# A change to a kernel

A Trainium2 kernel in raw Bass. Each change is traced through the code before it is run; then its result is given, and at the end why.

## The inputs

From the reference program:

~~~python
kernel_name = 'mk_metaformer_d1_conv_nchw128_348d61'
_drawn_inputs = setup_inputs
def setup_inputs(seed: int = 0):
    np.random.seed(seed)
    _w = jnp.asarray
    def _rec_inputs():
        import jax
        import jax.numpy as jnp
        _gk = jax.random.key(seed)
        x = -0.000125 + 0.9999 * jax.random.normal(jax.random.fold_in(_gk, 1), (16, 128, 128, 128), jnp.float32)
        return x
    x = _rec_inputs()
    def _L0_conv_setup():
        import jax, jax.numpy as jnp
        import numpy as np
        HEADS = 4
        DIM_HEAD = 32
        DIM = 128
        HIDDEN = HEADS * DIM_HEAD
        key = jax.random.key(seed)
        k1, k2, k3, k4 = jax.random.split(key, 4)
        b, c, h, w = (16, DIM, 128, 128)
        x = jax.random.normal(k1, (b, c, h, w), dtype=jnp.float32)
        w_qkv = jax.random.normal(k2, (HIDDEN * 3, DIM), dtype=jnp.float32) * (1.0 / np.sqrt(DIM))
        w_out = jax.random.normal(k3, (DIM, HIDDEN), dtype=jnp.float32) * (1.0 / np.sqrt(HIDDEN))
        b_out = jax.random.normal(k4, (DIM,), dtype=jnp.float32) * 0.01
        g = jnp.ones((DIM,), dtype=jnp.float32)
        return {'x': x, 'w_qkv': w_qkv, 'w_out': w_out, 'b_out': b_out, 'g': g}
    _L0_conv_all = _L0_conv_setup()
    _L0_conv_in = {k: v for k, v in _L0_conv_all.items() if k in ('w_qkv', 'w_out', 'b_out', 'g', )}
    del _L0_conv_all
    def _L0_ffn_setup():
        import jax, jax.numpy as jnp
        import numpy as np
        BN_EPS = 1e-05
        key = jax.random.key(seed)
        k1, k2, k3 = jax.random.split(key, 3)
        B, T, I, H = (64, 2048, 128, 128)
        x = jax.random.normal(k1, (B, T, I), dtype=jnp.float32)
        W = jax.random.normal(k2, (H, I), dtype=jnp.float32) * (1.0 / np.sqrt(I))
        V = jnp.linalg.qr(jax.random.normal(k3, (H, H), dtype=jnp.float32))[0]
        gamma = jnp.ones((H,), dtype=jnp.float32)
        beta = jnp.zeros((H,), dtype=jnp.float32)
        return {'x': x, 'W': W, 'V': V, 'gamma': gamma, 'beta': beta}
    _L0_ffn_all = _L0_ffn_setup()
    _L0_ffn_in = {k: v for k, v in _L0_ffn_all.items() if k in ('W', 'V', 'gamma', 'beta', )}
    del _L0_ffn_all
    return {
        "x": x,
        "L0_conv_w_qkv": _L0_conv_in["w_qkv"],
        "L0_conv_w_out": _L0_conv_in["w_out"],
        "L0_conv_b_out": _L0_conv_in["b_out"],
        "L0_conv_g": _L0_conv_in["g"],
        "L0_ffn_W": _L0_ffn_in["W"],
        "L0_ffn_V": _L0_ffn_in["V"],
        "L0_ffn_gamma": _L0_ffn_in["gamma"],
        "L0_ffn_beta": _L0_ffn_in["beta"],
    }
def setup_inputs(seed=0):
    import zlib
    import numpy as np
    out = dict(_drawn_inputs(seed))
    spreads = {'L0_conv_g': (1.0, 0.2), 'L0_ffn_gamma': (1.0, 0.6), 'L0_ffn_beta': (0.0, 0.556)}
    factors = {'L0_conv_w_qkv': 8.0, 'L0_conv_w_out': 8.0}
    for name, (base, spread) in spreads.items():
        noise = np.random.default_rng([zlib.crc32(name.encode()), seed]).standard_normal(out[name].shape)
        drawn = base * np.exp(spread * noise) if base else spread * noise
        out[name] = jnp.asarray(drawn.astype(out[name].dtype))
    for name, factor in factors.items():
        out[name] = (out[name] * factor).astype(out[name].dtype)
    return out
~~~

## The kernel

This version passes the check below. Parts that the changes do not touch are left out, as marked.

~~~python
import numpy as np
import concourse.bass as bass
from concourse import mybir
from contextlib import ExitStack
F32 = mybir.dt.float32
I32 = mybir.dt.int32
ALU = mybir.AluOpType
ACT = mybir.ActivationFunctionType
AX = mybir.AxisListType.X
C = 128
HEADS = 4
DH = C // HEADS
CH = 512
TL = CH // 128
SEG = 1024
SG = 4
ST = CH // SG
# ... lines 18 to 27 left out
def build(nc, x, w_qkv, w_out, b_out, g, W, V, gamma, beta, out):
    B, _, N = x.shape
    NC = N // CH
    J = N // SEG
    NB = SEG // T
    COLS = B * J
    CC = COLS // 2
    XP = 1
    IPM = SEG // ST
    TOK = B * N
    assert J % SG == 0 and IPM % 4 == 0 and ST % T == 0 and SG % XP == 0 and NB % 2 == 0 and CC * GS <= 512
    assert WARM <= NG // 2
    assert B % 2 == 0 and ST == 2 * T and NB % 4 == 0
    assert WARM % 2 == 0 and CC % Q == 0 and CC == C and C == 4 * Q and XP == 1
# ... lines 42 to 47 stand in the diff
            return ctx.enter_context(nc.semaphore(name))
        def sb(name, shape, dt=F32, stack=ctx):
            return stack.enter_context(nc.sbuf_tensor(name, shape, dt))
        bank = [ctx.enter_context(nc.psum_tensor(f"bank{i}", [C, 512], F32)) for i in range(8)]
        ident = sb("ident", [C, C])
        VT = sb("VT", [C, C])
        WzT = sb("WzT", [C, C])
        zbias = sb("zbias", [C, 1])
        r_all = sb("r_all", [C, TOK // C])
        r_t = [sb(f"r_t{p}", [C, COLS // Q, T]) for p in range(2)]
        y = [sb(f"y{c}", [C, RING, GS, CC]) for c in range(2)]
        y_start = [sb(f"y_start{c}", [C, CC]) for c in range(2)]
        n_sweeps = sb("n_sweeps", [1, 1], I32)
        w_in, ident_ok = sem("w_in"), sem("ident_ok")
# ... lines 62 to 71 stand in the diff
            sem(s) for s in ("img_init", "img_rz", "gs_sb", "gT_ps", "gT_sb", "ctx_ps", "ctx_sb", "m_ps", "m_sb"))
        x2_in = [sem(f"x2_in{i}") for i in range(4)]
        q_in = [sem(f"q_in{i}") for i in range(4)]
        o_ps, o_sq, o_sum, o_var, o_rstd, o_nrm, on_ps, x1_sb, x1T_ps, s_bn, s_mv, s_var, s_rstd, gram_ps, s_kept, thT_sb = (
            sem(s) for s in ("o_ps", "o_sq", "o_sum", "o_var", "o_rstd", "o_nrm", "on_ps", "x1_sb", "x1T_ps", "s_bn", "s_mv", "s_var",
                             "s_rstd", "gram_ps", "s_kept", "thT_sb"))
        W_mid, qkv_mid = sem("W_mid"), sem("qkv_mid")
        x1_st = [sem(f"x1_st{i}") for i in range(4)]
        r_perm, rT_ps, rT_sb, r_st = (sem(s) for s in ("r_perm", "rT_ps", "rT_sb", "r_st"))
        bn_c, bn_ps, bn_var, bn_veps, bn_rstd, bn_w, bn_wps, bn_done = (
            sem(s) for s in ("bn_c", "bn_ps", "bn_var", "bn_veps", "bn_rstd", "bn_w", "bn_wps", "bn_done"))
        settled = {e.engine: sem(f"settled_{n}") for n, e in (("sp", nc.sync), ("pool", nc.gpsimd), ("dve", nc.vector))}
        r_in = [sem(f"r_in{p}") for p in range(2)]
        x1_in = [[sem(f"x1_in{c}{p}") for p in range(2)] for c in range(2)]
        out_st = [[sem(f"out_st{c}{p}") for p in range(2)] for c in range(2)]
        start_ok = [sem(f"start_ok{c}") for c in range(2)]
        r_wide = [sem(f"r_wide{c}") for c in range(2)]
        th_ok = [sem(f"th_ok{c}") for c in range(2)]
        z_done = [sem(f"z_done{c}") for c in range(2)]
        pre_ps = [sem(f"pre_ps{c}") for c in range(2)]
        y_sb = [sem(f"y_sb{c}") for c in range(2)]
        slot_free = [sem(f"slot_free{c}") for c in range(2)]
        a = ExitStack()
        def sa(name, shape, dt=F32):
            return sb(name, shape, dt, a)
# ... lines 97 to 103 left out
        WoT = sa("WoT", [C, C])
        bias_rows = sa("bias_rows", [C, C])
        WT = sa("WT", [C, C])
        head_mask = sa("head_mask", [C, C])
        tmp = sa("tmp", [C, C])
        small = sa("small", [C, 16])
        cert_row = sa("cert_row", [1, 4])
        minus_half = sa("minus_half", [C, TL])
        veps = sa("veps", [C, 3, TL])
        zeros = sa("zeros", [C, 2 * (C + 1)])
        rP = sa("rP", [C, 2, IPM, CC])
        rT = sa("rT", [C, 2, SEG])
        cov = sa("cov", [C, C + 1])
        Wz = sa("Wz", [C, C])
# ... lines 118 to 127 stand in the diff
        alpha = sa("alpha", [C, 4])
        Gs = sa("Gs", [C, C])
        GT = sa("GT", [C, C])
        ctxT = sa("ctxT", [C, C])
        MT = sa("MT", [C, C])
        ek = sa("ek", [C, 2, CH])
        ekT = sa("ekT", [C, 2, CH])
        q_mx = sa("q_mx", [C, TL * HEADS])
        qs = sa("qs", [C, 4, CH])
        q_sum = sa("q_sum", [C, TL * HEADS])
        q_inv = sa("q_inv", [C, 2, TL * HEADS])
        qhT = sa("qhT", [C, 2, CH])
        q_image = sa("q_image", [C, N])
        x2in = sa("x2in", [C, 4, CH])
        qin = sa("qin", [C, 4, CH])
        sq = sa("sq", [C, 2, CH])
        ssq = sa("ssq", [C, 2, TL])
        orstd = sa("orstd", [C, 2, TL])
        onT = sa("onT", [C, 2, CH])
        s6 = sa("s6", [C, TL, 6])
        smv = sa("smv", [C, 2, TL, 2])
        srstd = sa("srstd", [C, 2, TL])
        thT = sa("thT", [C, 2, TL, C + 1])
# ... lines 151 to 157 stand in the diff
        class Step:
            def __init__(self, b, s, k=None, last=B):
                self.b, self.s, self.k, self.last = b, s, k, last
            def has(self, lag):
                if not isinstance(self.b, int):
                    assert 2 * NC + self.s >= lag
                    return True
                n, end = self.b * NC + self.s - lag, (B if lag < NC else self.last) * NC
                if self.k is not None:
                    assert (0 <= n) == (0 <= n + NC - 1 - self.s) and (n < end) == (n + NC - 1 - self.s < end)
                return 0 <= n < end
            def upto(self, lag):
                return self.b * NC + (0 if self.k is None else self.k * 4) + self.s - lag + 1
            def slot(self, lag, ring):
                return (self.s - lag) % ring
            def in_slot(self, lag, ring):
                return self.b * (NC // ring) + (0 if self.k is None else self.k * (4 // ring)) + (self.s - lag) // ring + 1
# ... lines 175 to 183 left out
            def has(self, lag):
                if self.k is not None:
                    assert lag <= self.s < self.s + NC - HEAD
                return 0 <= self.s - lag < NC
# ... lines 188 to 210 left out
        r_banks = [[bank[3], bank[4]], [bank[6], bank[7]]]
# ... lines 212 to 222 left out
        z_b = [[bank[1], bank[2]], [bank[3], bank[4]]]
        r_b = [[bank[5], bank[0]], [bank[6], bank[7]]]
# ... lines 225 to 233 left out
        def scan_dma(sp):
# ... lines 235 to 240 left out
            with sp.Fori(0, sweeps) as w:
                start, turns = w * SWEEP + WARM, w * (NB // 2)
                def loads_r(blk, p, used):
                    if used is not None:
                        for c in range(2):
                            sp.wait_ge(th_ok[c], used)
                            settle(sp)
                    load_r(blk, p)
                def reload(c, blk, p, stored):
                    sp.wait_ge(out_st[c][p], stored * 16 * (B // 2))
                    settle(sp)
                    load_x1(sp, c, blk, p)
                def store(c, p, until, lo, hi, n, between=None):
                    sp.wait_ge(slot_free[c], w * SWEEP + RING + until)
                    settle(sp)
# ... lines 256 to 289 left out
                for p in range(2):
                    sp.wait_ge(out_st[0][p], (turns + NB // 2) * 16 * (B // 2))
                    settle(sp)
                    sp.wait_ge(out_st[1][p], ((late_stored + NB // 2 + 1) if p == 0 else (turns + NB // 2)) * 16 * (B // 2))
                    settle(sp)
# ... lines 295 to 344 left out
        def scan_vector(dve):
            def block_steps(group, p, loaded, first, ahead, skip=0):
                n = NG - skip
                def widen(g, c):
# ... lines 349 to 353 left out
                    dve.transpose(r_b[c][g % 2][:], r_t[q][:, c * (CC // Q):(c + 1) * (CC // Q), h * GS:(h + 1) * GS]
                                  .rearrange("p i u -> p u i").unsqueeze(3).to_broadcast([C, GS, CC // Q, Q])).then_inc(r_wide[c], 1)
                def scale(g, c):
# ... lines 357 to 365 left out
                    dve.tensor_tensor(th_t[c][:, g % 2], x1_t[c][tile][:, :, h * GS:(h + 1) * GS].rearrange("p q u -> p u q"),
                                      r_b[c][g % 2][:].rearrange("p (u q) -> p u q", u=GS), ALU.mult).then_inc(th_ok[c], 1)
                def turn(g, c):
# ... lines 369 to 372 left out
                    scale(g, c)
# ... lines 374 to 417 left out
        def _(sp):
# ... lines 419 to 425 left out
            sp.dma_start(b_rows[:], b_out.partition_broadcast(C)).then_inc(w_in, 16)
# ... lines 427 to 429 left out
            def load_a1(b, c):
                sp.dma_start(xin[:, c % 4, :].rearrange("c (s n) -> c s n", n=ST), chunk(b, c)).then_inc(x_in[c % 4], 16)
            def load_x2(b, c):
                sp.dma_start(x2in[:, c % 4, :].rearrange("c (s n) -> c s n", n=ST), chunk(b, c)).then_inc(x2_in[c % 4], 16)
            def load_q(c):
                sp.dma_start(qin[:, c % 4, :], q_image[:, c * CH:(c + 1) * CH]).then_inc(q_in[c % 4], 16)
            def store_x1(half, b, c):
                cols = bass.ds(b * J + (SG * (c // IPM) - half * CC), SG)
                src = x1o[:, c % 4, :].rearrange("c (s n) -> c s n", n=ST)
                blk, done = c % IPM * 2, x1_st[c % 4]
                if half == 0:
                    for k in range(2):
                        sp.dma_start(x1_s[0][blk + k, :, cols, :], src[:, :, k * T:(k + 1) * T]).then_inc(done, 16)
                    sp.sem_inc(done, 16)
                else:
                    sp.dma_start(x1_s[1][blk, :, cols, T // 2:T], src[:, :, 0:T // 2]).then_inc(done, 16)
                    sp.dma_start(x1_s[1][blk + 1, :, cols, :], src[:, :, T // 2:T // 2 + T]).then_inc(done, 16)
                    sp.dma_start(x1_s[1][(blk + 2) % NB, :, cols, 0:T // 2], src[:, :, T // 2 + T:ST]).then_inc(done, 16)
            def of(b, s):
                return (b + s // NC, s % NC)
# ... lines 450 to 458 stand in the diff
                        if S.has(A2):
# ... lines 460 to 471 stand in the diff
            with sp.Fori(2, B // 2 + 1) as b:
                image(b, NC, (0, 0))
            image(B // 2 + 1, NC, (0, 1))
            with sp.Fori(B // 2 + 2, B - 1) as b:
                image(b, NC, (1, 1))
            image(B - 1, NC, (1, 1))
            image(B, NC, (1, 1))
            image(B + 1, TAIL, (1, 1))
            for u in range(4):
                sp.wait_ge(x1_st[u], B * (NC // 4) * 48)
            sp.wait_ge(gram_ps, B * NC)
            load_x1(sp, 0, NB - 1, 1)
            load_x1(sp, 1, 0, 0)
# ... lines 485 to 487 left out
        def _(pe):
# ... lines 489 to 492 left out
            for i, s in enumerate(srcs):
                pe.transpose(bank[1][:, i * C:(i + 1) * C], s, ident[:]).then_inc(wT_ps, 1)
            pe.wait_ge(W_mid, 1)
            for i, s in enumerate([W_in[:], V_in[:]]):
                pe.transpose(bank[2][:, i * C:(i + 1) * C], s, ident[:]).then_inc(wT_ps, 1)
            pe.wait_ge(wT_sb, 6)
            pe.matmul(bank[3][:, 0:C], VT[:], VT[:], start=True, stop=True).then_inc(wT_ps, 1)
            pe.wait_ge(cert, 1)
            pe.transpose(bank[3][0:1, C:2 * C], small[:, 0:1], ident[:]).then_inc(wT_ps, 1)
            pe.matmul(bank[0][:, 0:2 * (C + 1)], zeros[:, 0:C], zeros[:], start=True, stop=False, skip_group_check=True)
            pe.wait_ge(setup, 1)
            def tile(t):
                return slice(t * C, (t + 1) * C)
            def step(S):
                if S.has(0):
                    pe.wait_ge(x_in[S.slot(0, 4)], 16 * S.in_slot(0, 4))
                    if S.has(1):
                        pe.wait_ge(xT_sb, S.upto(1))
                    for t in range(TL):
                        i = pe.transpose(xT_b[:, tile(t)], xin[:, S.slot(0, 4), tile(t)], ident[:])
                    i.then_inc(xT_ps, 1)
                if S.has(A2):
                    pe.wait_ge(q_in[S.slot(A2, 4)], 16 * S.in_slot(A2, 4))
                    if S.at(D):
                        pe.wait_ge(m_sb, S.b)
                    if S.has(A2 + 1):
                        pe.wait_ge(o_nrm, S.upto(A2 + 1))
                    for t in range(TL):
                        i = pe.matmul(o_b[:, tile(t)], qin[:, S.slot(A2, 4), tile(t)], MT[:], start=True, stop=True)
                    i.then_inc(o_ps, 1)
                if S.has(A2 + 1):
                    pe.wait_ge(o_nrm, S.upto(A2 + 1))
                    if S.has(5):
                        pe.wait_ge(qh_sb, S.upto(5))
                    for t in range(TL):
                        i = pe.transpose(oq_b[:, tile(t)], onT[:, S.slot(A2 + 1, 2), tile(t)], ident[:])
# ... lines 529 to 545 stand in the diff
                    if S.has(3):
                        pe.wait_ge(ek_sb, S.upto(3))
                    pe.matmul(k_b[:], WkT[:], xh[:, S.slot(2, 2), :], start=True, stop=True).then_inc(k_ps, 1)
                    if S.has(3):
                        pe.wait_ge(q_sub, S.upto(3))
                    if S.at(4):
                        pe.wait_ge(gT_sb, S.b)
                    if S.at(5):
                        pe.wait_ge(ctx_sb, S.b)
                    if S.at(6):
                        pe.wait_ge(m_sb, S.b)
                    for t in range(TL):
                        i = pe.matmul(q_b[:, tile(t)], xh[:, S.slot(2, 2), tile(t)], WqT[:], start=True, stop=True)
                    i.then_inc(q_ps, 1)
                if S.has(4):
                    pe.wait_ge(q_nrm, S.upto(4))
                    if S.has(A2 + 1):
                        pe.wait_ge(x1_sb, S.upto(A2 + 1))
                    for t in range(TL):
                        i = pe.transpose(oq_b[:, tile(t)], qhT[:, S.slot(4, 2), tile(t)], ident[:])
                    i.then_inc(qh_ps, 1)
                if S.has(A2 + 2):
                    pe.wait_ge(x1_sb, S.upto(A2 + 2))
                    if S.has(A2 + 3):
                        pe.wait_ge(thT_sb, S.upto(A2 + 3))
                    for t in range(TL):
                        i = pe.transpose(x1T_b[:, tile(t)], x1o[:, S.slot(A2 + 2, 4), tile(t)], ident[:])
                    i.then_inc(x1T_ps, 1)
                if S.has(A2 + 4):
                    pe.wait_ge(thT_sb, S.upto(A2 + 4))
                    if S.has(3):
                        pe.wait_ge(g_res, S.upto(3))
                    if S.at(3):
                        pe.wait_ge(gs_sb, S.b)
                    for t in range(TL):
# ... lines 581 to 593 stand in the diff
                    if S.s == 3:
                        pe.wait_ge(gs_sb, S.b)
                        pe.transpose(q_b[:, 0:C], Gs[:], ident[:]).then_inc(gT_ps, 1)
                    elif S.s == 4:
                        pe.wait_ge(gT_sb, S.b)
                        pe.matmul(q_b[:, 0:C], WvT[:], GT[:], start=True, stop=True).then_inc(ctx_ps, 1)
                    else:
                        pe.wait_ge(ctx_sb, S.b)
                        pe.matmul(q_b[:, 0:C], ctxT[:], WoT[:], start=True, stop=True).then_inc(m_ps, 1)
            def tail(S):
                if S.has(0):
                    pe.wait_ge(q_in[S.slot(0, 4)], 16 * S.in_slot(0, 4))
                    if S.k is None and S.s < 2:
                        pe.wait_ge(m_sb, B)
                        pe.wait_ge(o_nrm, (B - 1) * NC)
                        pe.wait_ge(ek_sb, B * NC)
# ... lines 610 to 614 left out
                if S.has(2):
                    pe.wait_ge(o_nrm, S.upto(2))
                    pe.wait_ge(x1_sb, S.upto(3))
                    if S.k is None and S.s == 2:
                        pe.wait_ge(qh_sb, B * NC)
                    for t in range(TL):
                        i = pe.transpose(oq_b[:, tile(t)], onT[:, S.slot(2, 2), tile(t)], ident[:])
                    i.then_inc(on_ps, 1)
                if S.has(3):
# ... lines 624 to 628 left out
                    for t in range(TL):
                        i = pe.transpose(x1T_t[S.slot(3, 2)][:, tile(t)], x1o[:, S.slot(3, 4), tile(t)], ident[:])
# ... lines 631 to 638 left out
            for half in range(2):
                pe.wait_ge(r_perm, half + 1)
                for i in range(IPM):
                    t = pe.transpose(r_banks[half][i // 4][:, i % 4 * C:(i % 4 + 1) * C], rP[:, half, i, :], ident[:])
                    if i % 4 == 3:
                        t.then_inc(rT_ps, 1)
            pe.wait_ge(bn_c, 1)
            pe.matmul(bank[1][:, 0:C + 1], WT[:], cov[:], start=True, stop=True).then_inc(bn_ps, 1)
            pe.wait_ge(bn_w, 1)
            pe.transpose(bank[2][:, 0:C], Wz[:], ident[:]).then_inc(bn_wps, 1)
            pe.wait_ge(bn_done, 1)
            scan_tensor(pe)
        @block.scalar
        def _(act):
            act.wait_ge(wT_ps, 6)
            for i, d in enumerate([WqT[:], WkT[:], WvT[:], WoT[:]]):
                act.copy(d, bank[1][:, i * C:(i + 1) * C]).then_inc(wT_sb, 1)
# ... lines 656 to 666 stand in the diff
                if S.has(A2):
                    act.wait_ge(o_ps, S.upto(A2))
                    if S.has(A2 + 2):
                        act.wait_ge(o_sum, S.upto(A2 + 2))
                    act.activation(sq[:, S.slot(A2, 2), :], o_b[:], ACT.Square).then_inc(o_sq, 1)
                if S.has(3):
                    act.wait_ge(q_sub, S.upto(3))
                    act.activation(qs[:, S.slot(3, 4), :], qs[:, S.slot(3, 4), :], ACT.Exp).then_inc(q_exp, 1)
                if S.has(A2 + 3):
                    p = S.slot(A2 + 3, 2)
                    act.wait_ge(s_rstd, S.upto(A2 + 3))
                    if S.has(A2 + 5):
                        act.wait_ge(gram_ps, S.upto(A2 + 5))
                    for t in range(TL):
                        i = act.activation(thT[:, p, t, 0:C], x1T_b[:, t * C:(t + 1) * C], ACT.Copy, scale=srstd[:, p, t:t + 1])
# ... lines 682 to 695 stand in the diff
                    if S.has(A2 + 2):
                        act.wait_ge(on_ps, S.upto(A2 + 2))
                    for t in range(TL):
                        i = act.activation(onT[:, p, t * C:(t + 1) * C], o_b[:, t * C:(t + 1) * C], ACT.Copy,
                                           scale=orstd[:, p, t:t + 1])
                    i.then_inc(o_nrm, 1)
                if S.has(2):
                    act.wait_ge(k_max, S.upto(2))
                    if S.has(4):
                        act.wait_ge(ekT_ps, S.upto(4))
                    p = S.slot(2, 2)
                    act.activation(ek[:, p, :], k_b[:], ACT.Exp, bias=nmax[:, p:p + 1]).then_inc(ek_sb, 1)
                if S.has(4):
                    act.wait_ge(qh_ps, S.upto(4))
                    if S.has(4 + NC):
                        act.wait_ge(q_in[S.slot(4 + A2, 4)], 16 * S.in_slot(4 + NC, 4))
                    act.copy(q_image[:, bass.ds(S.in_image(4) * CH, CH)], oq_b[:]).then_inc(qh_sb, 1)
                if S.has(2):
                    if S.has(6):
                        act.wait_ge(g_res, S.upto(6))
                    a4, p = S.slot(2, 4), S.slot(2, 2)
                    act.activation(alpha[:, a4:a4 + 1], nmax[:, 1 - p:2 - p], ACT.Exp, bias=nmax[:, p:p + 1], scale=-1.0).then_inc(al_sb, 1)
            def tail(S):
                if S.has(5):
# ... lines 720 to 722 left out
                    for t in range(TL):
                        i = act.activation(thT[:, p, t, 0:C], x1T_t[p][:, t * C:(t + 1) * C], ACT.Copy, scale=srstd[:, p, t:t + 1])
# ... lines 725 to 730 left out
                if S.has(1):
# ... lines 732 to 734 left out
                    for t in range(TL):
                        i = act.activation(onT[:, p, t * C:(t + 1) * C], o_t[p][:, t * C:(t + 1) * C], ACT.Copy,
                                           scale=orstd[:, p, t:t + 1])
                    i.then_inc(o_nrm, 1)
            images(act, step, tail)
            for half in range(2):
                for i in range(2):
                    act.wait_ge(rT_ps, 2 * half + i + 1)
                    act.copy(rT[:, half, i * 512:(i + 1) * 512], r_banks[half][i][:]).then_inc(rT_sb, 1)
# ... lines 744 to 747 left out
        def _(pool):
            pool.memset(minus_half[:], -0.5)
            pool.memset(ident[:], 0.0).then_inc(setup_pool, 1)
            pool.wait_ge(setup_pool, 1)
            pool.affine_select(out=ident[:], in_=ident[:], compare_op=ALU.not_equal, fill=1.0, base=0,
                               pattern=[[-1, C]], channel_multiplier=1).then_inc(ident_ok, 1)
            def step(S):
                if S.has(A2 + 3):
                    p = S.slot(A2 + 3, 2)
                    pool.wait_ge(s_mv, S.upto(A2 + 3))
                    if S.has(A2 + 4):
                        pool.wait_ge(s_rstd, S.upto(A2 + 4))
                    settle(pool)
                    pool.tensor_scalar(veps[:, 2, :], smv[:, p, :, 1], 1e-5, None, ALU.add).then_inc(s_var, 1)
                    if S.has(A2 + 5):
                        pool.wait_ge(thT_sb, S.upto(A2 + 5))
# ... lines 764 to 769 stand in the diff
                        pool.wait_ge(qh_ps, S.upto(6))
                    pool.tensor_tensor(qhT[:, S.slot(4, 2), :].rearrange("q (h d) -> q h d", d=DH),
                                       qs[:, S.slot(4, 4), :].rearrange("q (h d) -> q h d", d=DH),
                                       q_inv[:, S.slot(4, 2), :].unsqueeze(2).to_broadcast([C, TL * HEADS, DH]),
                                       ALU.mult).then_inc(q_nrm, 1)
                if S.has(A2):
                    p = S.slot(A2, 2)
                    pool.wait_ge(o_sum, S.upto(A2))
                    if S.has(A2 + 1):
                        pool.wait_ge(o_rstd, S.upto(A2 + 1))
                    settle(pool)
                    pool.tensor_scalar(veps[:, 1, :], ssq[:, p, :], 1.0 / C, 1e-5, ALU.mult, ALU.add).then_inc(o_var, 1)
                    if S.has(A2 + 2):
# ... lines 783 to 796 stand in the diff
                if S.has(0):
                    p = S.slot(0, 2)
                    pool.wait_ge(x_mv, S.upto(0))
                    if S.has(1):
# ... lines 801 to 810 stand in the diff
                    pool.wait_ge(s_mv, S.upto(4))
                    pool.wait_ge(s_rstd, S.upto(5))
                    settle(pool)
                    pool.tensor_scalar(veps[:, 2, :], smv[:, p, :, 1], 1e-5, None, ALU.add).then_inc(s_var, 1)
                    pool.wait_ge(thT_sb, S.upto(6))
                    pool.wait_ge(s_kept, S.upto(6))
                    pool.wait_ge(s_var, S.upto(4))
                    pool.tensor_tensor(srstd[:, p, :], veps[:, 2, :], minus_half[:], ALU.pow).then_inc(s_rstd, 1)
                if S.has(0):
                    p = S.slot(0, 2)
                    pool.wait_ge(o_sum, S.upto(0))
                    pool.wait_ge(o_rstd, S.upto(1))
                    settle(pool)
                    pool.tensor_scalar(veps[:, 1, :], ssq[:, p, :], 1.0 / C, 1e-5, ALU.mult, ALU.add).then_inc(o_var, 1)
                    pool.wait_ge(o_nrm, S.upto(2))
                    pool.wait_ge(o_var, S.upto(0))
                    pool.tensor_tensor(orstd[:, p, :], veps[:, 1, :], minus_half[:], ALU.pow).then_inc(o_rstd, 1)
# ... lines 828 to 833 left out
            pool.wait_ge(bn_veps, 1)
            pool.tensor_tensor(small[:, 10:11], small[:, 13:14], minus_half[:, 0:1], ALU.pow).then_inc(bn_rstd, 1)
            pool.wait_ge(bn_done, 1)
            scan_pool(pool)
        @block.vector
        def _(dve):
            step_n = [0]
            def chain(ins):
                step_n[0] += 1
                ins.then_inc(dve_chain, 1)
                dve.wait_ge(dve_chain, step_n[0])
            chain(dve.memset(head_mask[:], 0.0))
            for h in range(HEADS):
# ... lines 847 to 854 stand in the diff
            dve.tensor_tensor(wqkv_in[:], wqkv_in[:], w_mean[:].unsqueeze(2).to_broadcast([C, 3, C]), ALU.subtract).then_inc(qkv_mid, 1)
            chain(dve.tensor_reduce(small[:, 3:4], b_rows[:], AX, ALU.add))
            chain(dve.tensor_scalar(small[:, 4:5], small[:, 3:4], 1.0 / C, None, ALU.mult))
            chain(dve.tensor_scalar(bias_rows[:], b_rows[:], small[:, 4:5], 1.0 / HEADS, ALU.subtract, ALU.mult))
            chain(dve.tensor_reduce(small[:, 14:15], W_in[:], AX, ALU.add))
            chain(dve.tensor_scalar(small[:, 15:16], small[:, 14:15], 1.0 / C, None, ALU.mult))
            dve.tensor_scalar(W_in[:], W_in[:], small[:, 15:16], None, ALU.subtract).then_inc(W_mid, 1)
            dve.wait_ge(W_mid, 1)
            dve.wait_ge(wT_sb, 6)
            chain(dve.tensor_reduce(small[:, 1:2], WoT[:], AX, ALU.add))
            chain(dve.tensor_scalar(small[:, 2:3], small[:, 1:2], 1.0 / C, None, ALU.mult))
            chain(dve.tensor_scalar(WoT[:], WoT[:], small[:, 2:3], None, ALU.subtract))
            dve.wait_ge(wT_ps, 7)
            dve.tensor_reduce(small[:, 0:1], bank[3][:, 0:C], AX, ALU.add, apply_absolute_value=True).then_inc(cert, 1)
            dve.wait_ge(wT_ps, 8)
            chain(dve.tensor_reduce(cert_row[:, 0:1], bank[3][0:1, C:2 * C], AX, ALU.max))
            chain(dve.tensor_scalar(cert_row[:, 1:2], cert_row[:, 0:1], CONTRACT, None, ALU.is_le))
            dve.tensor_scalar(n_sweeps[:], cert_row[:, 1:2], float(1 - J), float(J), ALU.mult, ALU.add).then_inc(setup, 1)
            def step(S):
                if S.has(0):
                    dve.wait_ge(xT_ps, S.upto(0))
                    if S.has(1):
                        dve.wait_ge(x_mv, S.upto(1))
                    for t in range(TL):
                        i = dve.bn_stats(bn6[:, t, :], xT_b[:, t * C:(t + 1) * C])
                    i.then_inc(x_bn, 1)
                if S.at(5):
                    dve.wait_ge(ctx_ps, S.b)
                    dve.tensor_tensor(ctxT[:], q_b[:, 0:C], head_mask[:], ALU.mult).then_inc(ctx_sb, 1)
# ... lines 884 to 888 left out
                if S.has(A2 + 1):
                    u = S.slot(A2 + 1, 4)
                    dve.wait_ge(on_ps, S.upto(A2 + 1))
                    dve.wait_ge(x2_in[u], 16 * S.in_slot(A2 + 1, 4))
                    if S.has(A2 + 5):
                        dve.wait_ge(x1T_ps, S.upto(A2 + 5))
                        dve.wait_ge(x1_st[u], 48 * S.in_slot(A2 + 5, 4))
                    dve.scalar_tensor_tensor(x1o[:, u, :], oq_b[:], cols_in[:, 2:3], x2in[:, u, :], ALU.mult, ALU.add).then_inc(x1_sb, 1)
# ... lines 897 to 902 left out
                if S.has(0):
                    p = S.slot(0, 2)
                    if S.has(2):
                        dve.wait_ge(x_var, S.upto(2))
                    dve.wait_ge(x_bn, S.upto(0))
                    settle(dve)
                    for t in range(TL):
                        i = dve.bn_aggr(mv[:, p, t, :], bn6[:, t, :])
                    i.then_inc(x_mv, 1)
                if S.at(3):
                    dve.wait_ge(g_ps, S.b * NC)
                    if S.has(A2 + 5):
                        dve.wait_ge(gram_ps, S.upto(A2 + 5))
# ... lines 916 to 921 stand in the diff
                        dve.wait_ge(g_ps, S.upto(4))
                    if S.has(A2 + 5):
                        dve.wait_ge(gram_ps, S.upto(A2 + 5))
                    if S.at(3):
                        dve.wait_ge(gs_sb, S.b)
                    a4 = S.slot(3, 4)
                    dve.tensor_scalar(G, G, alpha[:, a4:a4 + 1], None, ALU.mult).then_inc(g_res, 1)
                if S.has(2):
                    dve.wait_ge(k_ps, S.upto(2))
                    if S.has(3):
                        dve.wait_ge(k_max, S.upto(3))
                    dve.tensor_reduce(ncmax[:], k_b[:], AX, ALU.max, negate=True).then_inc(kc_max, 1)
                    dve.wait_ge(q_ps, S.upto(2))
# ... lines 935 to 939 left out
                    if S.has(3):
                        dve.wait_ge(al_sb, S.upto(3))
# ... lines 942 to 944 left out
                    dve.wait_ge(kc_max, S.upto(2))
                    dve.tensor_scalar(nmax[:, p:p + 1], ncmax[:], nmax[:, 1 - p:2 - p], None, ALU.min).then_inc(k_max, 1)
# ... lines 947 to 949 left out
                    dve.tensor_tensor(qs[:, S.slot(2, 4), :].rearrange("q (h d) -> q h d", d=DH), qv,
                                      q_mx[:].unsqueeze(2).to_broadcast([C, TL * HEADS, DH]), ALU.subtract).then_inc(q_sub, 1)
# ... lines 952 to 963 left out
                if S.has(A2 + 2):
# ... lines 965 to 968 left out
                    settle(dve)
# ... lines 970 to 972 left out
                if S.has(3):
# ... lines 974 to 976 left out
                    dve.reciprocal(q_inv[:, S.slot(3, 2), :], q_sum[:]).then_inc(q_rec, 1)
            def tail(S):
                if S.has(2):
                    u = S.slot(2, 4)
                    dve.wait_ge(on_ps, S.upto(2))
                    dve.wait_ge(x2_in[u], 16 * S.in_slot(2, 4))
                    dve.wait_ge(x1T_ps, S.upto(6))
                    dve.wait_ge(x1_st[u], 48 * S.in_slot(6, 4))
                    dve.scalar_tensor_tensor(x1o[:, u, :], oq_b[:], cols_in[:, 2:3], x2in[:, u, :], ALU.mult, ALU.add).then_inc(x1_sb, 1)
# ... lines 986 to 990 left out
                if S.has(3):
# ... lines 992 to 999 left out
                    settle(dve)
# ... lines 1001 to 1009 left out
            dve.tensor_scalar(cov[:], gram, 1.0 / TOK, None, ALU.mult).then_inc(bn_c, 1)
            dve.wait_ge(bn_ps, 1)
            chain(dve.tensor_tensor(tmp[:], bank[1][:, 0:C], W_in[:], ALU.mult))
            chain(dve.tensor_reduce(small[:, 6:7], tmp[:], AX, ALU.add))
            chain(dve.tensor_copy(small[:, 7:8], bank[1][:, C:C + 1]))
            chain(dve.tensor_tensor(small[:, 8:9], small[:, 7:8], small[:, 7:8], ALU.mult))
            dve.tensor_tensor(small[:, 9:10], small[:, 6:7], small[:, 8:9], ALU.subtract).then_inc(bn_var, 1)
            dve.wait_ge(bn_rstd, 1)
            chain(dve.tensor_tensor(small[:, 11:12], small[:, 10:11], cols_in[:, 0:1], ALU.mult))
            dve.tensor_scalar(Wz[:], W_in[:], small[:, 11:12], None, ALU.mult).then_inc(bn_w, 1)
            chain(dve.tensor_tensor(small[:, 12:13], small[:, 7:8], small[:, 11:12], ALU.mult))
            chain(dve.tensor_tensor(zbias[:], cols_in[:, 1:2], small[:, 12:13], ALU.subtract))
            dve.wait_ge(bn_wps, 1)
            dve.tensor_copy(WzT[:], bank[2][:, 0:C]).then_inc(bn_done, 1)
            scan_vector(dve)
_INS = ["x", "L0_conv_w_qkv", "L0_conv_w_out", "L0_conv_g", "L0_conv_b_out", "L0_ffn_W", "L0_ffn_V", "L0_ffn_gamma", "L0_ffn_beta"]
def program(nc, shapes):
    t = {n: nc.dram_tensor(f"in_{n}", s, F32, kind="ExternalInput").ap() for n, s in shapes.items()}
    out = nc.dram_tensor("out", shapes["x"], F32, kind="ExternalOutput").ap()
# ... lines 1029 to 1039 left out
~~~

## The check

Each version is built for the chip and then run in the instruction-level simulator with its race detector on. The run must end, and the outputs must be finite and agree with the reference within bounds. A version can fail by a data race, a semaphore race, a deadlock, NaN or inf, wrong values, a read of memory that it has not written, or a refusal by the build. The simulator fills memory that was never written with NaN and refuses most reads of bytes that still belong to an earlier tile. The race detector takes semaphore waits and drains, with what follows from them, as order. Queue order serves between TensorE's matmuls and transposes, except in the row-tile case below; on another engine it does not order a compute instruction's write after an earlier compute instruction's read, whatever the distance. It also counts as data races, when nothing orders them, two engines on one PSUM bank and 32-partition quadrant, reads included; two matmuls from different row tiles of one tiling mode into one bank and quadrant; and two Pool instructions in which different Q7 cores both read or both write the same 16 partitions, the cores being counted from each operand's start partition. A wait on an engine's compute instruction covers its earlier compute instructions. Most reads of SBUF or PSUM bytes last written under another tensor's name are refused, padding included.

## Change 1, to the kernel above

~~~diff
--- before.py
+++ after.py
@@ -42,6 +42,7 @@
     assert NC > FIRST + 8 and NC % 8 == 0 and B >= 4 and B % 2 == 0
     x1_s = [nc.dram_tensor(f"x1_scratch{c}", (NB, C, CC, T), F32).ap() for c in range(2)]
     r_s = nc.dram_tensor("r_scratch", (NB, Q, COLS // Q, T), F32).ap()
+    row_s = nc.dram_tensor("row_scratch", (2, CH), F32).ap()
     x_v = x.rearrange("b c (m s n) -> b c m s n", s=SG, n=SEG)
     with ExitStack() as ctx:
         def sem(name):
@@ -62,10 +63,12 @@
         wT_ps, cert = sem("wT_ps"), sem("cert")
         wT_sb, setup, setup_pool, dve_chain = (sem(s) for s in ("wT_sb", "setup", "setup_pool", "dve_chain"))
         x_in = [sem(f"x_in{i}") for i in range(4)]
-        xT_ps, x_bn, xT_sb, x_mv, x_var, x_rstd, ln = (
-            sem(s) for s in ("xT_ps", "x_bn", "xT_sb", "x_mv", "x_var", "x_rstd", "ln"))
-        xh_ps, xh_sb, k_ps, kc_max, k_max, al_sb, ek_sb, ekT_ps, ekT_sb, g_res, g_ps = (
-            sem(s) for s in ("xh_ps", "xh_sb", "k_ps", "kc_max", "k_max", "al_sb", "ek_sb", "ekT_ps", "ekT_sb", "g_res", "g_ps"))
+        xT_ps, x_bn, xT_sb, x_mv, x_var, x_rstd, x_std = (
+            sem(s) for s in ("xT_ps", "x_bn", "xT_sb", "x_mv", "x_var", "x_rstd", "x_std"))
+        row_st = [sem(f"row_st{i}") for i in range(2)]
+        row_in = [sem(f"row_in{i}") for i in range(2)]
+        xh_sb, k_ps, kc_max, k_max, al_sb, ek_sb, ekT_ps, ekT_sb, g_res, g_ps = (
+            sem(s) for s in ("xh_sb", "k_ps", "kc_max", "k_max", "al_sb", "ek_sb", "ekT_ps", "ekT_sb", "g_res", "g_ps"))
         q_ps, q_max, q_sub, q_exp, q_tot, q_rec, q_nrm, qh_ps, qh_sb = (
             sem(s) for s in ("q_ps", "q_max", "q_sub", "q_exp", "q_tot", "q_rec", "q_nrm", "qh_ps", "qh_sb"))
         img_init, img_rz, gs_sb, gT_ps, gT_sb, ctx_ps, ctx_sb, m_ps, m_sb = (
@@ -118,10 +121,10 @@
         xin = sa("xin", [C, 4, CH])
         bn6 = sa("bn6", [C, TL, 6])
         mv = sa("mv", [C, 2, TL, 2])
-        rstd = sa("rstd", [C, 2, TL])
+        rstd = sa("rstd", [C, 4, TL])
+        rows = sa("rows", [C, 2, CH])
         w_mean = sa("w_mean", [C, 3])
-        xTs = sa("xTs", [C, 2, CH])
-        xhT = sa("xhT", [C, 4, TL, C + 1])
+        xTs = sa("xTs", [C, 4, TL, C + 1])
         xh = sa("xh", [C, 2, CH])
         nmax = sa("nmax", [C, 2])
         ncmax = sa("ncmax", [C, 1])
@@ -151,7 +154,7 @@
         x1o = sa("x1o", [C, 4, CH])
         gram, G = bank[0][:, 0:C + 1], bank[0][:, C + 1:2 * (C + 1)]
         xT_b, k_b, q_b, o_b, x1T_b = bank[1], bank[2], bank[3], bank[4], bank[5]
-        kx_b, oq_b = bank[6], bank[7]
+        ekT_b, oq_b = bank[6], bank[7]
         o_t, x1T_t = [o_b, k_b], [x1T_b, q_b]
         def settle(eng):
             eng.sem_inc(settled[eng.engine], 1)
@@ -450,9 +453,17 @@
             def image(b, steps, halves):
                 for s in range(steps):
                     S = Step(b, s)
-                    if S.has(-4):
-                        sp.wait_ge(xT_ps, S.upto(0))
-                        load_a1(*of(b, s + 4))
+                    if S.has(1):
+                        row = row_s[S.slot(1, 2)]
+                        sp.wait_ge(x_rstd, S.upto(1))
+                        if S.has(3):
+                            sp.wait_ge(xh_sb, S.upto(3))
+                        sp.dma_start(row.rearrange("(t p) -> p t", p=C), rstd[:, S.slot(1, 4), :], allow_slow_non_contiguous=True).then_inc(
+                            row_st[S.slot(1, 2)], 16)
+                    if S.has(-2):
+                        if S.has(2):
+                            sp.wait_ge(xh_sb, S.upto(2))
+                        load_a1(*of(b, s + 2))
                     if S.has(A2 - 4):
                         sp.wait_ge(qh_sb, S.upto(A2 - 4))
                         settle(sp)
@@ -460,12 +471,15 @@
                             sp.wait_ge(o_ps, S.upto(A2))
                         settle(sp)
                         load_q(of(b, s - A2 + 4)[1])
+                    if S.has(1):
+                        sp.wait_ge(row_st[S.slot(1, 2)], 16 * S.in_slot(1, 2))
+                        sp.dma_start(rows[:, S.slot(1, 2), :], row.partition_broadcast(C)).then_inc(row_in[S.slot(1, 2)], 16)
                     if S.has(A2 + 1):
                         sp.wait_ge(x1_sb, S.upto(A2 + 1))
                         store_x1(halves[s >= D + 1], *of(b, s - A2 - 1))
                     if S.has(A2 - 3):
                         load_x2(*of(b, s - A2 + 3))
-            for i in range(4):
+            for i in range(2):
                 load_a1(0, i)
             image(0, NC, (0, 0))
             image(1, NC, (0, 0))
@@ -529,17 +543,18 @@
                     i.then_inc(on_ps, 1)
                 if S.has(4):
                     pe.wait_ge(g_res, S.upto(4))
+                    pe.wait_ge(x_std, S.upto(4))
                     pe.wait_ge(ekT_sb, S.upto(4))
                     for t in range(TL):
-                        i = pe.matmul(G, ekT[:, S.slot(4, 2), tile(t)], xhT[:, S.slot(4, 4), t, :], start=False, stop=False,
+                        i = pe.matmul(G, ekT[:, S.slot(4, 2), tile(t)], xTs[:, S.slot(4, 4), t, :], start=False, stop=False,
                                       skip_group_check=True)
                     i.then_inc(g_ps, 1)
                 if S.has(3):
                     pe.wait_ge(ek_sb, S.upto(3))
-                    if S.has(2):
-                        pe.wait_ge(xh_sb, S.upto(2))
-                    for t in range(TL):
-                        i = pe.transpose(kx_b[:, tile(t)], ek[:, S.slot(3, 2), tile(t)], ident[:])
+                    if S.has(4):
+                        pe.wait_ge(ekT_sb, S.upto(4))
+                    for t in range(TL):
+                        i = pe.transpose(ekT_b[:, tile(t)], ek[:, S.slot(3, 2), tile(t)], ident[:])
                     i.then_inc(ekT_ps, 1)
                 if S.has(2):
                     pe.wait_ge(xh_sb, S.upto(2))
@@ -581,13 +596,6 @@
                         i = pe.matmul(gram, thT[:, S.slot(A2 + 4, 2), t, 0:C], thT[:, S.slot(A2 + 4, 2), t, :], start=False, stop=False,
                                       skip_group_check=True)
                     i.then_inc(gram_ps, 1)
-                if S.has(1):
-                    pe.wait_ge(ln, S.upto(1))
-                    if S.has(3):
-                        pe.wait_ge(ekT_sb, S.upto(3))
-                    for t in range(TL):
-                        i = pe.transpose(kx_b[:, tile(t)], xhT[:, S.slot(1, 4), t, 0:C], ident[:])
-                    i.then_inc(xh_ps, 1)
                 if S.at(3) or S.at(4) or S.at(5):
                     if S.has(2):
                         pe.wait_ge(q_sub, S.upto(2))
@@ -656,11 +664,6 @@
             for i, d in enumerate([WT[:], VT[:]]):
                 act.copy(d, bank[2][:, i * C:(i + 1) * C]).then_inc(wT_sb, 1)
             def step(S):
-                if S.has(2):
-                    act.wait_ge(xh_ps, S.upto(2))
-                    if S.has(4):
-                        act.wait_ge(q_ps, S.upto(4))
-                    act.copy(xh[:, S.slot(2, 2), :], kx_b[:]).then_inc(xh_sb, 1)
                 if S.at(4):
                     act.wait_ge(gT_ps, S.b)
                     act.copy(GT[:], q_b[:, 0:C]).then_inc(gT_sb, 1)
@@ -682,14 +685,18 @@
                     i.then_inc(thT_sb, 1)
                 if S.has(0):
                     act.wait_ge(x_bn, S.upto(0))
-                    if S.has(2):
-                        act.wait_ge(ln, S.upto(2))
-                    act.copy(xTs[:, S.slot(0, 2), :], xT_b[:]).then_inc(xT_sb, 1)
+                    if S.has(4):
+                        act.wait_ge(g_ps, S.upto(4))
+                    act.copy(xTs[:, S.slot(0, 4), :, 0:C], xT_b[:].rearrange("n (t c) -> n t c", c=C)).then_inc(xT_sb, 1)
                 if S.has(3):
                     act.wait_ge(ekT_ps, S.upto(3))
                     if S.has(5):
                         act.wait_ge(g_ps, S.upto(5))
-                    act.copy(ekT[:, S.slot(3, 2), :], kx_b[:]).then_inc(ekT_sb, 1)
+                    act.wait_ge(x_rstd, S.upto(3))
+                    for t in range(TL):
+                        i = act.activation(ekT[:, S.slot(3, 2), t * C:(t + 1) * C], ekT_b[:, t * C:(t + 1) * C], ACT.Copy,
+                                           scale=rstd[:, S.slot(3, 4), t:t + 1])
+                    i.then_inc(ekT_sb, 1)
                 if S.has(A2):
                     p = S.slot(A2, 2)
                     act.wait_ge(o_rstd, S.upto(A2))
@@ -764,6 +771,12 @@
                         pool.wait_ge(s_kept, S.upto(A2 + 5))
                     pool.wait_ge(s_var, S.upto(A2 + 3))
                     pool.tensor_tensor(srstd[:, p, :], veps[:, 2, :], minus_half[:], ALU.pow).then_inc(s_rstd, 1)
+                if S.has(2):
+                    pool.wait_ge(x_in[S.slot(2, 4)], 16 * S.in_slot(2, 4))
+                    if S.has(4):
+                        pool.wait_ge(q_ps, S.upto(4))
+                    pool.wait_ge(row_in[S.slot(2, 2)], 16 * S.in_slot(2, 2))
+                    pool.tensor_tensor(xh[:, S.slot(2, 2), :], xin[:, S.slot(2, 4), :], rows[:, S.slot(2, 2), :], ALU.mult).then_inc(xh_sb, 1)
                 if S.has(4):
                     pool.wait_ge(q_rec, S.upto(4))
                     if S.has(6):
@@ -783,14 +796,6 @@
                         pool.wait_ge(o_nrm, S.upto(A2 + 2))
                     pool.wait_ge(o_var, S.upto(A2))
                     pool.tensor_tensor(orstd[:, p, :], veps[:, 1, :], minus_half[:], ALU.pow).then_inc(o_rstd, 1)
-                if S.has(1):
-                    p = S.slot(1, 2)
-                    pool.wait_ge(x_rstd, S.upto(1))
-                    pool.wait_ge(xT_sb, S.upto(1))
-                    if S.has(5):
-                        pool.wait_ge(g_ps, S.upto(5))
-                    pool.tensor_tensor(xhT[:, S.slot(1, 4), :, 0:C], xTs[:, p, :].rearrange("n (t c) -> n t c", c=C),
-                                       rstd[:, p, :].unsqueeze(2).to_broadcast([C, TL, C]), ALU.mult).then_inc(ln, 1)
                 if S.has(A2 + 3):
                     pool.wait_ge(s_rstd, S.upto(A2 + 3))
                     pool.tensor_copy(r_all[:, bass.ds((S.upto(A2 + 3) - 1) * TL, TL)], srstd[:, S.slot(A2 + 3, 2), :]).then_inc(s_kept, 1)
@@ -801,10 +806,10 @@
                         pool.wait_ge(x_rstd, S.upto(1))
                     settle(pool)
                     pool.tensor_scalar(veps[:, 0, :], mv[:, p, :, 1], 1e-6, None, ALU.add).then_inc(x_var, 1)
-                    if S.has(2):
-                        pool.wait_ge(ln, S.upto(2))
+                    if S.has(4):
+                        pool.wait_ge(ekT_sb, S.upto(4))
                     pool.wait_ge(x_var, S.upto(0))
-                    pool.tensor_tensor(rstd[:, p, :], veps[:, 0, :], minus_half[:], ALU.pow).then_inc(x_rstd, 1)
+                    pool.tensor_tensor(rstd[:, S.slot(0, 4), :], veps[:, 0, :], minus_half[:], ALU.pow).then_inc(x_rstd, 1)
             def tail(S):
                 if S.has(4):
                     p = S.slot(4, 2)
@@ -847,8 +852,6 @@
                 dve.memset(head_mask[h * DH:(h + 1) * DH, h * DH:(h + 1) * DH], 1.0)
             dve.memset(zeros[:], 0.0)
             chain(dve.memset(thT[:, :, :, C:C + 1], 1.0))
-            for i in range(4):
-                chain(dve.memset(xhT[:, i, :, C:C + 1], 1.0))
             dve.wait_ge(w_in, 8 * 16)
             chain(dve.tensor_reduce(w_mean[:], wqkv_in[:], AX, ALU.add))
             chain(dve.tensor_scalar(w_mean[:], w_mean[:], 1.0 / C, None, ALU.mult))
@@ -916,6 +919,11 @@
                     dve.reciprocal(small[:, 5:6], G[:, C:C + 1]).then_inc(img_rz, 1)
                     dve.wait_ge(img_rz, S.b)
                     dve.tensor_scalar(Gs[:], G[:, 0:C], small[:, 5:6], DH ** -0.5 / N, ALU.mult, ALU.mult).then_inc(gs_sb, 1)
+                if S.has(1):
+                    dve.wait_ge(x_rstd, S.upto(1))
+                    if S.has(5):
+                        dve.wait_ge(g_ps, S.upto(5))
+                    dve.reciprocal(xTs[:, S.slot(1, 4), :, C], rstd[:, S.slot(1, 4), :]).then_inc(x_std, 1)
                 if S.has(3):
                     dve.wait_ge(al_sb, S.upto(3))
                     if S.has(4):
~~~

### Trace

1. Hunks in order.
   - DRAM `row_s` (2, CH) is added.
   - Semaphores: `ln` and `xh_ps` go; `x_std`, `row_st[2]` and `row_in[2]` come.
   - SBUF: `rstd` goes from ring 2 to 4, `rows` is new, `xTs` becomes [C,4,TL,C+1], `xhT` goes.
   - Bank 6 is renamed `ekT_b`.
   - SP: stores the rstd row, prefetches x at distance 2, and broadcasts the row into `rows`; the prologue loads two chunks.
   - PE: G takes `xTs` and waits `x_std`; the ek transpose waits `ekT_sb`; the xh transpose goes.
   - ACT: the xh copy goes, the `xTs` copy waits `g_ps`, and the `ekT` copy scales by rstd.
   - Pool: writes `xh` and no longer writes `xhT`; the rstd write waits `ekT_sb`.
   - DVE: the ones memsets go, and a reciprocal writes column C.

2. Arithmetic. Old G was the sum of ek * (rstd * x), with a ones column. New G is the sum of (ek * rstd) * x, and its last column is (ek * rstd) * (1/rstd) = ek. `rstd[p,t]` belongs to token t*128+p. `row.rearrange("(t p) -> p t", p=C)` puts it at t*128+p, the column order of `xin` and of `tile(t)`. Then `xh[c,n] = xin[c,n]*rows[n]`, as before. No mean was subtracted from x in the old code either; `wqkv_in` is centred. Values agree up to rounding.

3. Space and counts. `rows` adds 2*512*4 = 4096 bytes. Old `xTs` (4096) and `xhT` (8256) go, new `xTs` takes 8256, `rstd` adds 32. Net growth is 32 bytes per partition. Semaphores grow by 3; the printed lists stand well below 256.

4. Is `xin` overwritten early? At SP step s, chunk s+2 goes to slot (s+2)%4, last held by chunk s-2. `sp.wait_ge(xh_sb, S.upto(2))` is count s-1, the Pool product of chunk s-2. PE also read that slot. Pool had waited `row_in`, which follows `x_rstd`, `x_mv`, `x_bn` and `xT_ps`, so the transpose is covered. Trips: s=0 loads chunk 2 and s=1 chunk 3, both into fresh slots. s=2 loads chunk 4 into slot 0 after `xh_sb`>=1. The prologue has chunks 0 and 1, so none is missed or doubled. For b=B-1, `has(-2)` ends at s=NC-3, chunk B*NC-1. PE and Pool both wait 16*in_slot, and the next increment of that semaphore follows `xh_sb`, so no later increment can satisfy the wait.

5. Row path. Chunk s-1 uses slot (s-1)%2. SP waits `x_rstd`>=s, then `xh_sb` upto(3), which is s-2, so chunk s-3 has been multiplied. Pool had waited `row_in` for chunk s-3, so the DRAM row was read and `rows` is free. The second DMA waits `row_st`. Middle value: s=9 gives slot 0, in_slot = 8//2+1 = 5, wait 80, the fifth use. At s=0 of image b: slot 1, in_slot = b*16-1+1 = 16b with NC=32, also right. In image B only s=0 has lag 1, which stores the last chunk. The Trainium skill's DMA page says a DMA reading what another wrote needs the first's full completion count; that wait is present, and counts are multiples of 16.

6. Does the build accept those DMAs? The destination is [128,4] with last stride 128 elements, the source four contiguous fp32. That skill page says a non-contiguous last dimension lowers to one descriptor per element: about 512 here, far under the limit. The explicit `allow_slow_non_contiguous=True` addresses it. Whether the keyword is spelled as the builder wants is not shown. `partition_broadcast(C)` on a 1-D DRAM view has the form used for `b_out`.

7. `rstd` ring of 4. Pool writes chunk s over chunk s-4. ACT's scale read is covered by `ekT_sb` upto(4). DVE's reciprocal of chunk s-4 ran at DVE step s-3, before the `x_mv` of chunk s that Pool waits. The DMA read ended at `row_st`, before the `row_in` that Pool waited at step s-2. All three readers close.

8. `xTs`. ACT writes chunk s after `g_ps` upto(4), the read of chunk s-4. DVE writes column C of chunk s-1 after `g_ps` upto(5), chunk s-5. PE reads chunk s-4 after `x_std` upto(4) and `ekT_sb` upto(4); ACT's chunk s-4 copy precedes that ekT work. All 129 columns are written before the first read. Data and column C are disjoint bytes, so the two writers need no mutual order.

9. Bank 6. PE writes chunk s-3 after ACT finished chunk s-4 (`ekT_sb` upto(4)). Only ACT reads it there. `ekT` slot reuse keeps `g_ps` upto(5). The scale operand is a [C,1] SBUF column, legal for ACTIVATE. Pool's new product has all operands in SBUF, starting at partition 0, so each core keeps its own partitions.

10. `xh` slot reuse: Pool waits `q_ps` upto(4), and the k matmul of that chunk precedes it on PE. Consumers wait `xh_sb` upto(2).

11. Removed ACT ordering. PE no longer learns through `xh_sb` that ACT reached step s. Its bank writes still wait explicitly: `k_b` on `ek_sb`, `oq_b` on `qh_sb` and `x1_sb`, `o_b` on `o_nrm`, `x1T_b` on `thT_sb`. DVE's `nmax` write has `al_sb` upto(3). For Pool, the old `ln` to `xh_sb` path ordered Pool step s-1 before PE's k matmul; the new increment is in Pool step s and covers more. Lines 935-951 are partly left out; nothing visible there loses an order.

12. Can SP's queue close a cycle? Pool step s needs `row_in` of chunk s-2, issued in SP step s-1. SP step s-1 needs at most `xh_sb` of chunk s-3 (Pool s-1), `o_ps` of PE step s-1, and `x1_sb` after the row is issued. PE's o and on work of step s-1 precedes its `xh_sb` wait, and needs `o_nrm` and `qh_sb` from ACT step s-2. ACT's new `g_ps` upto(4) is in PE step s before the `xh_sb` wait, fed by `g_res`, `x_std` and `ekT_sb` of earlier steps. Pool's `ekT_sb` upto(4) is ACT step s-1. DVE's `x_rstd` upto(1) is Pool step s-1. No cycle appears.

13. At step 3 DVE waits `g_ps` b*NC, from PE step 3. Its `x_std` operand was made at DVE step 0, before that wait. This closes too.

14. `settle` is absent from the new SP and Pool code. Its body is the one printed line `eng.sem_inc(settled[eng.engine], 1)`. The printed `load_a1` and `store_x1` issue after plain waits, and the check counts semaphore waits as order, so the new accesses are ordered by their printed waits.

15. Weighing: no printed line yields a race, stall, unwritten read or wrong value. The riskiest access is the refill of `xin` at distance 2 against Pool's late read, closed by `sp.wait_ge(xh_sb, S.upto(2))`. The remaining risk is the builder's view of the scattered DRAM row, and left-out lines. The forecast is a pass.

Verdict before the run: it passes the check (chance of passing: 80 in 100).

### Result

The version failed with a data race.

~~~text
PsumBankConflict: PSUM bank conflict (core 0): PE WRITE(bank7) and the earlier Activation READ(bank7) both use PSUM bank 7, partitions 0-31, and nothing orders them: the earlier instruction is Activation instruction #27 and engine PE is only synchronized with Activation instructions through #26.
Prior Instruction I-11712 : ACT TensorCopy wait:S[qh_ps]>=1 out=[dt.float32@q_image_set:[[16384, 128], [1, 512]]] in=[dt.float32@bank7_set:[[512, 128], [1, 512]]]  update:S[qh_sb]++1
Current Instruction I-5572 :  PE Matmult wait:S[q_nrm]>=2 out=[dt.float32@bank7_set:[[512, 128], [1, 128]]] in=[dt.float32@ident_set:[[128, 128], [1, 128]], dt.float32@qhT_set+512:[[1024, 128], [1, 128]]] start_tensor_calc=True stop_tensor_calc=True is_transpose=True tile_size=(128, 128) tile_position=(0, 0) 
~~~

## Trying a fix

PE transposes `qhT` slot 1 into bank 7 after `q_nrm`>=2, which is chunk 1 at step 5. ACT instruction #27 is its copy of chunk 0 out of `oq_b`, the one that raises `qh_sb` at step 4; PE is ordered only through #26. The transpose waits `q_nrm` and, from lag A2+1 on, `x1_sb`; the `qh_sb` wait stands only in the `on` block, absent this early. Before the change, ACT raised `xh_sb` at the start of step 5, after the whole of its step 4, and PE awaited it. Change 1 moved that increment to Pool. `ek_sb` upto(3) stops just before the copy. The qh transpose itself needs `qh_sb` upto(5). Of ACT's step only the alpha activation also follows `ek_sb`; DVE's `al_sb` wait guards it.

~~~diff
--- before.py
+++ after.py
@@ -575,4 +575,6 @@
                 if S.has(4):
                     pe.wait_ge(q_nrm, S.upto(4))
+                    if S.has(5):
+                        pe.wait_ge(qh_sb, S.upto(5))
                     if S.has(A2 + 1):
                         pe.wait_ge(x1_sb, S.upto(A2 + 1))
~~~

At step 5 the new wait asks for `qh_sb`>=1, exactly the copy named, and later steps ask for the preceding chunk. That copy belongs to ACT step s-1 and needs `qh_ps` of PE step s-1, so no cycle arises; once the `on` block runs, the wait repeats one already met. No space or semaphore is added. The remaining risk is another order once carried by ACT's `xh_sb` or `xh_ps`, especially in left-out lines. Chance of passing: 82 in 100.

The patched version passed the check.

The pass confirms that `qh_sb` upto(5) was the missing order and that no second fault hid behind it in the simulator; the patched version was not run on a chip. It cures the fault: the transpose now waits for the copy from its own bank, and nothing of change 1 is taken back. No other printed place needs mending.

## Why change 1 failed

The rule that decides the case is that two engines on one PSUM bank and 32-partition quadrant need an order. It is in the check and in the Trainium skill's PSUM page. ACT's own queue order behind its `xh_sb` increment had protected the bank. By that page a run on a chip can go wrong too: an overlap raises `PSUM_COLLISION`, and the colliding reader mostly gets wrong data. How often the two meet on a chip was not run.

The trace in hindsight. Step 11 went wrong. It asked the right question, what PE loses when `xh_sb` leaves ACT, but closed bank 7 with "`oq_b` on `qh_sb` and `x1_sb`" without reading the conditions. Both waits stand under `if S.has(A2 + 1):`, so neither runs in the first image when chunk 1 is transposed.

Running PE and ACT by hand at step 5, with each wait that really executes, would have shown it. Pool's `qh_ps` wait needs `S.has(6)` and proves only a PE write, so the new path through Pool does not help.

Step 14 judged plain waits enough for the new SP accesses. The patched version passed with them unchanged, which bears that out for this check. Step 15's claim that no printed line yields a race rests on step 11 and falls with it: the lines that decide this pair are printed. The recounted numbers of steps 3, 4 and 5 hold.

To carry over. When a semaphore's increment moves to another engine, list every reuse of a PSUM bank or of SBUF bytes that the old increment covered indirectly, on the waiting engine and on the engines that wait on it in turn, and check each remaining wait with its `has` condition, the first image's steps included.
